# Mamba block, six-layer windowed-attention transformer and gated residual output

A Trainium2 kernel in raw Bass, and a series of changes to it. Each change is traced through the code, then its result is given.

`kernel_body` runs three phases: `mamba_phase` fills `XT` and `ST`, `transformer_phase` updates `XT` through six layers over eight batches, and `gate_phase` combines both with `xin` and stores the result. In the transformer phase every compute engine runs its own step function through `whole`: a "pro" step, a "first" step, a loop of "mid" steps, a "last" step and a "tail" step. The Tensor engine projects, transposes, scores and multiplies into PSUM banks; the Scalar and Vector engines evacuate these banks and do softmax and normalisation; the Pool engine scales `AB` and sets constants. Ordering between engines is by explicit semaphores; in this phase `val`, `base` and `prev` compute most of their counts from the event lists. The Vector engine also waits on its own `dve_link` after instructions whose results its next instruction reads.

## The inputs

The reference program's inputs, by name, type and shape:

~~~text
L0_attn_x: float32 [8, 256, 128]
L0_attn_rms_w: float32 [128]
L0_attn_in_W: float32 [128, 512]
L0_attn_in_b: float32 [512]
L0_attn_conv_w: float32 [256, 4]
L0_attn_conv_b: float32 [256]
L0_attn_A_log: float32 [256, 16]
L0_attn_dbc_W: float32 [256, 48]
L0_attn_dbc_b: float32 [48]
L0_attn_dup_W: float32 [16, 256]
L0_attn_dup_b: float32 [256]
L0_attn_out_W: float32 [256, 128]
L0_attn_out_b: float32 [128]
L0_ffn_Wqkv: float32 [6, 128, 3072]
L0_ffn_q_scale: float32 [6, 64]
L0_ffn_k_scale: float32 [6, 64]
L0_ffn_Wo: float32 [6, 1024, 128]
L0_ffn_ln_g: float32 [6, 128]
L0_ffn_ln_b: float32 [6, 128]
L0_ffn_W1: float32 [6, 128, 682]
L0_ffn_b1: float32 [6, 682]
L0_ffn_W2: float32 [6, 341, 128]
L0_ffn_b2: float32 [6, 128]
~~~

## The kernel

This version passes the check below. Parts that the changes do not touch are left out, as marked.

~~~python
from contextlib import ExitStack
import numpy as np
import concourse.bass as bass
from concourse import mybir
ALU = mybir.AluOpType
ACT = mybir.ActivationFunctionType
AX_X = mybir.AxisListType.X
F32 = mybir.dt.float32
BF16 = mybir.dt.bfloat16
P = 128
NB, SEQ, DM = 8, 256, 128
TILES = SEQ // P
DEPTH, HEADS, DH, WIN = 6, 16, 64, 32
INNER = HEADS * DH
GROUPS, GH = 4, 4
FFI = int(DM * 4 * 2 / 3)
FFC = [(0, 128), (128, 128), (256, FFI - 256)]
STEPS = DEPTH * NB
DI, NST, KC, DTR = 256, 16, 4, 16
DBLK = DI // P
NP_ = 4
PIECES = NST // NP_
QK_SCALE = 8.0
MASKED = -1e37
VH = DH + 1
MVEC = 10 + DBLK * (KC + NST)
NVEC = 9
QK = [f"QK{g}{t}" for g in range(4) for t in range(2)]
VS = [f"V{n}" for n in range(4)]
RING = {
# ... lines 31 to 37 left out
GT = [f"{g}{t}" for g in range(4) for t in range(2)]
TRS = ["00", "01", "10", "11", "MEANp", "20", "21", "30", "31"]
DVE_LINKS = {"pro": 3, "first": 15, "mid": 19, "last": 16, "tail": 4}
KINDS = ["pro", "first", "mid", "last", "tail"]
def _sub(lists, keep):
    return {k: [e for e in v if keep(e)] for k, v in lists.items()}
def _per(pro, first, mid, last, tail):
    return dict(zip(KINDS, (pro, first, mid, last, tail)))
TRALL = _per([], [x for x in TRS if x != "MEANp"], TRS, TRS, ["MEANp"])
ATT = _per([], GT, GT, GT, [])
GRP = _per([], list("0123"), list("0123"), list("0123"), [])
NXT = _per(QK, QK, QK, [], [])
EV = {
# ... lines 51 to 70 left out
def _len(x):
    return x if isinstance(x, int) else len(x)
def base(sem, kind, s):
    e = {k: _len(EV[sem][k]) for k in KINDS}
    if kind == "pro":
# ... lines 76 to 82 left out
    return b if kind == "last" else b + e["last"]
def val(sem, ev, kind, s):
    return base(sem, kind, s) + (EV[sem][kind].index(ev) + 1)
def prev(sem, ev, kind, s):
    p = {"first": "pro", "mid": "mid", "last": "mid", "tail": "last"}[kind]
    names = EV[sem][p]
    return base(sem, kind, s) - (len(names) - 1 - names.index(ev))
# ... lines 90 to 96 left out
class Memory:
    def __init__(self, nc, ctx):
        self.nc, self.ctx = nc, ctx
    def sb(self, name, shape, dt=F32):
        return self.ctx.enter_context(self.nc.sbuf_tensor(name, shape, dt))
    def sem(self, name):
        return self.ctx.enter_context(self.nc.semaphore(name))
def mamba_phase(nc, t, banks, ident, xin, XT, ST):
    NI = NB * TILES
    with ExitStack() as ctx:
# ... lines 107 to 128 left out
        XN = m.sb("XN", [P, NI, DM])
        HN = m.sb("HN", [P, NI, DM])
        HT = m.sb("HT", [P, NB, SEQ])
# ... lines 132 to 162 left out
        PJ, PC = 8, 7
# ... lines 164 to 169 left out
        SMALL_IN = 16 * len(loads)
        block = ctx.enter_context(nc.Block())
        @block.sync
        def _(sp):
            sp.dma_start(xin[:], t["x"].rearrange("b (i p) n -> p (b i) n", p=P)).then_inc(x_in, 16)
            for dst, src in loads:
                sp.dma_start(dst, src).then_inc(small_in, 16)
        @block.gpsimd
        def _(pool):
            pool.memset(XT[:, :, 0:1], 0.0).then_inc(zeroed, 1)
            pool.memset(x1p[:, :, 0:KC - 1], 0.0).then_inc(zeroed, 1)
        def pe_batch(pe, b, first):
            def unit(k):
                if k == 1 and not first:
                    pe.wait_ge(out_added, b)
                elif not (first and k < 2):
                    pe.wait_ge(proj_copied, b * PC + (k - 1 if k > 1 else 0))
                return proj[k % 2]
# ... lines 188 to 193 left out
            for c in range(DBLK):
                mm = pe.matmul(bk[0:DTR + 2 * NST, 0:SEQ], dbcW[:, c, :], x1s[:, c, :], start=c == 0, stop=c == 1)
            mm.then_inc(proj_full, 1)
            pe.wait_ge(proj_copied, b * PC + 5)
            for c in range(DBLK):
# ... lines 199 to 201 left out
            def rows(which, k, bks, full):
                for j in range(NP_):
                    mm = pe.matmul(bks[j // 2][:, (j % 2) * SEQ:(j % 2 + 1) * SEQ],
                                   sel[:, which * NST + k * NP_ + j, :], dbc[:], start=True, stop=True,
                                   skip_group_check=True)
                mm.then_inc(full, 1)
            for k in range(PIECES + 1):
                if k < PIECES:
# ... lines 210 to 215 left out
                if k > 0:
# ... lines 217 to 219 left out
                    for d in range(DBLK):
                        for j in range(NP_):
                            mm = pe.matmul(ybk[d][:, 0:SEQ], ident[:], hb[:, (k - 1) % 2, d, j, :],
                                           start=k == 1 and j == 0, stop=k == PIECES and j == NP_ - 1)
                    mm.then_inc(y_full, 1)
            bk = unit(7)
            pe.wait_ge(yg_done, DBLK * b + DBLK)
            for c in range(DBLK):
                mm = pe.matmul(bk[:, 0:SEQ], outW[:, c, :], yg[:, c, :], start=c == 0, stop=c == 1)
            mm.then_inc(proj_full, 1)
        @block.tensor
        def _(pe):
            pe.wait_ge(small_in, SMALL_IN)
            for n in range(8):
                pe.wait_ge(norm_done, n // 4 + 1)
                if n >= 2:
                    pe.wait_ge(tp_copied, n - 1)
                src = XN if n < 4 else HN
                for j in range(4):
                    mm = pe.transpose(proj[n % 2][:, j * P:(j + 1) * P], src[:, 4 * (n % 4) + j, :], ident[:])
                mm.then_inc(tp_full, 1)
            pe.wait_ge(tp_copied, 8)
            pe_batch(pe, 0, True)
            with pe.Fori(1, NB) as b:
                pe_batch(pe, b, False)
# ... lines 245 to 291 left out
        def _(act):
            act.wait_ge(small_in, SMALL_IN)
            act.activation(Aexp[:], Al, ACT.Exp).then_inc(aexp_done, 1)
            for k in range(2):
                act.wait_ge(var_done, k + 1)
                act.activation(lnv[:], var[:], ACT.Ln).then_inc(guess_done, 1)
                act.wait_ge(guess_done, 2 * k + 1)
                act.activation(guess[:], lnv[:], ACT.Exp, scale=-0.5).then_inc(guess_done, 1)
            for n in range(8):
                act.wait_ge(tp_full, n + 1)
                src = proj[n % 2][:].rearrange("p (b t) -> p b t", t=SEQ)
                i = n % 4
                if n < 4:
                    act.activation(XT[:, 2 * i:2 * i + 2, 1:SEQ + 1], src, ACT.Copy).then_inc(tp_copied, 1)
                else:
                    act.activation(HT[:, 2 * i:2 * i + 2, :], src, ACT.Identity, scale=rmsw).then_inc(tp_copied, 1)
            act_batch(act, 0, True)
            with act.Fori(1, NB) as b:
                act_batch(act, b, False)
        LINKS = (KC - 1) * DBLK + 4 * DBLK + DBLK + PIECES * DBLK
        def dve_batch(dve, b, first, before):
            count = [before]
            def link(ins):
                count[0] += 1
                ins.then_inc(dve_link, 1)
                dve.wait_ge(dve_link, b * LINKS + count[0])
# ... lines 318 to 330 left out
            for src, e, dst, e_done, done in ((cv, ce, x1s, cexp_done, x1_done), (gg, gx, gs, gexp_done, g_done)):
                for c in range(DBLK):
                    dve.wait_ge(e_done, DBLK * b + c + 1)
                    link(dve.tensor_scalar(den[:, c, :], e[:, c, :], 1.0, None, ALU.add))
                    link(dve.reciprocal(den[:, c, :], den[:, c, :]))
                    dve.tensor_tensor(dst[:, c, :], src[:, c, :], den[:, c, :], ALU.mult).then_inc(done, 1)
            for c in range(DBLK):
                dve.wait_ge(proj_copied, b * PC + 6 + c)
# ... lines 339 to 348 left out
            for k in range(PIECES):
# ... lines 350 to 362 left out
                for d in range(DBLK):
                    dve.wait_ge(b_free, n + 1)
                    flat = hb[:, k % 2, d].rearrange("p j t -> p (j t)")
                    dve.tensor_tensor_scan(flat, dA[:, k % 2, d].rearrange("p j t -> p (j t)"), flat, 0.0,
                                           ALU.mult, ALU.add).then_inc(scan_done, 1)
                dve.wait_ge(c_full, n + 1)
                for d in range(DBLK):
# ... lines 370 to 377 left out
            for c in range(DBLK):
                dve.wait_ge(g_done, DBLK * b + c + 1)
                dve.tensor_tensor(yg[:, c, :], ybk[c][:, 0:SEQ], gs[:, c, :], ALU.mult).then_inc(yg_done, 1)
            dve.wait_ge(proj_full, b * PJ + 8)
            dve.scalar_tensor_tensor(ST[:, b, :], proj[1][:, 0:SEQ], outb, XT[:, b, 1:SEQ + 1], ALU.add, ALU.add)\
# ... lines 383 to 385 left out
        def _(dve):
            count = [0]
            def link(ins):
                count[0] += 1
                ins.then_inc(dve_link, 1)
                dve.wait_ge(dve_link, count[0])
            def row(ap):
                return ap.rearrange("p (i o) -> p i o", o=1).broadcast_to([P, NI, DM])
            def rsqrt(k):
                dve.wait_ge(guess_done, 2 * k + 2)
                link(dve.tensor_tensor(newt[:], guess[:], guess[:], ALU.mult))
                link(dve.scalar_tensor_tensor(newt[:], newt[:], -0.5, var[:], ALU.mult, ALU.mult))
                link(dve.scalar_tensor_tensor(rstd[:], newt[:], 1.5, guess[:], ALU.add, ALU.mult))
            dve.wait_ge(x_in, 16)
            for i in range(NI):
                ins = dve.bn_stats(bst[:, i, :], xin[:, i, :])
            link(ins)
            for i in range(NI):
                ins = dve.bn_aggr(st2[:, i, :], bst[:, i, :])
            link(ins)
            dve.tensor_scalar(var[:], st2[:, :, 1], 1e-5, None, ALU.add).then_inc(var_done, 1)
            link(dve.tensor_copy(msq[:], st2[:, :, 0]))
            link(dve.tensor_tensor(XN[:], xin[:], row(msq[:]), ALU.subtract))
            dve.wait_ge(var_done, 1)
            rsqrt(0)
            dve.tensor_tensor(XN[:], XN[:], row(rstd[:]), ALU.mult).then_inc(norm_done, 1)
            dve.wait_ge(norm_done, 1)
            link(dve.tensor_tensor(HN[:], XN[:], XN[:], ALU.mult))
            link(dve.reduce_sum(msq[:], HN[:], AX_X))
            dve.tensor_scalar(var[:], msq[:], 1.0 / DM, 1e-6, ALU.mult, ALU.add).then_inc(var_done, 1)
            dve.wait_ge(var_done, 2)
            rsqrt(1)
            dve.tensor_tensor(HN[:], XN[:], row(rstd[:]), ALU.mult).then_inc(norm_done, 1)
            dve.wait_ge(aexp_done, 1)
            link(dve.tensor_scalar(Aneg[:], Aexp[:], -1.0, None, ALU.mult))
            dve.wait_ge(zeroed, 2)
            before = count[0]
            got = dve_batch(dve, 0, True, before)
            with dve.Fori(1, NB) as b:
                dve_batch(dve, b, False, before)
            assert got == LINKS, (got, LINKS)
def transformer_phase(nc, t, banks, scores_banks, ident, XT):
    with ExitStack() as ctx:
        m = Memory(nc, ctx)
        S = {name: m.sem(name) for name in EV}
# ... lines 431 to 440 left out
        xs = m.sb("xs", [P, SEQ])
        rt = m.sb("rt", [P, 2, TILES, 2, DH])
        sq = m.sb("sq", [P, 2, 512])
        qc = m.sb("qc", [P, 2, 512])
        qn = m.sb("qn", [P, 2, 512])
        AB = m.sb("AB", [P, 8, 512])
        ssq = m.sb("ssq", [P, 64])
        ssc = m.sb("ssc", [P, 64])
        lnq = m.sb("lnq", [P, 64])
        rs0 = m.sb("rs0", [P, 64])
        rs1 = m.sb("rs1", [P, 64])
        rinv = m.sb("rinv", [P, 64])
        qT = m.sb("qT", [P, 2, 2, SEQ])
        kT = m.sb("kT", [P, 2, 2, WIN + SEQ])
        V = m.sb("V", [P, TILES, HEADS, VH])
        mx = m.sb("mx", [P, 8])
        Pc = m.sb("Pc", [P, 2, 8, 2 * WIN])
        Pd = m.sb("Pd", [P, 2, 8, P])
        Pp = m.sb("Pp", [WIN, 2, GH, P])
        PT = m.sb("PT", [P, TILES, GH, P])
        PTp = m.sb("PTp", [P, GH, WIN])
        rden = m.sb("rden", [P, TILES, GH])
        On = m.sb("On", [P, TILES, INNER])
        OT = m.sb("OT", [P, 2 * GROUPS, SEQ])
        cur = m.sb("cur", [P, NVEC])
        xf = m.sb("xf", [P, SEQ])
        xc = m.sb("xc", [P, SEQ])
        sqx = m.sb("sqx", [P, SEQ])
        var = m.sb("fvar", [P, SEQ])
        lnx = m.sb("lnx", [P, SEQ])
        y0 = m.sb("y0", [P, SEQ])
        y1 = m.sb("y1", [P, SEQ])
        xy = m.sb("xy", [P, SEQ])
        xn = m.sb("xn", [P, SEQ])
        ge = m.sb("ge", [P, 3, SEQ])
        hh = m.sb("hh", [P, 3, SEQ])
        ebias = m.sb("ebias", [P, 1])
        ring, trb, sbk, ptb, ob = banks[0:2], banks[2], scores_banks, banks[5], banks[6:8]
        const_in, wqkv_in = m.sem("const_in"), m.sem("wqkv_in")
        wo_in, w1_in, w2_in = m.sem("wo_in"), m.sem("w1_in"), m.sem("w2_in")
        pool_set, act_link = m.sem("pool_set"), m.sem("act_link")
        POOL_SET = 7
        loads = [(identb[:], t["c_identb"]), (maskb[:], t["c_mask"]), (rot[:], t["c_rot"]),
                 (vecs[:], t["layer_vecs"]),
                 (qks[:, :, 0, :], t["q_scale"].partition_broadcast(P)),
                 (qks[:, :, 1, :], t["k_scale"].partition_broadcast(P))]
        CONST_IN = 16 * len(loads)
        block = ctx.enter_context(nc.Block())
        @block.sync
        def _(sp):
            def load_qkv(l, buf):
                w = t["Wqkv"][l]
                dst = wqkv[:, buf, 0:2 * INNER].rearrange("p (g c n) -> p g c n", g=GROUPS, c=2)
                for c in range(2):
                    sp.dma_start(dst[:, :, c, :], w[:, c * INNER:(c + 1) * INNER]
                                 .rearrange("p (g n) -> p g n", g=GROUPS)).then_inc(wqkv_in, 16)
                sp.dma_start(wqkv[:, buf, 2 * INNER:], w[:, 2 * INNER:]).then_inc(wqkv_in, 16)
            def load_wo(l):
                sp.dma_start(wo[:], t["Wo"][l].rearrange("(c p) n -> p c n", p=P)).then_inc(wo_in, 16)
            def load_ff(l):
                sp.dma_start(w1[:], t["W1"][l]).then_inc(w1_in, 16)
                sp.dma_start(w2[:, 0:2, :], t["W2"][l][0:2 * P, :].rearrange("(c p) n -> p c n", p=P))\
                  .then_inc(w2_in, 16)
                sp.dma_start(w2[0:FFI - 2 * P, 2, :], t["W2"][l][2 * P:FFI, :]).then_inc(w2_in, 16)
            load_qkv(0, 0)
            for dst, src in loads:
                sp.dma_start(dst, src).then_inc(const_in, 16)
            load_wo(0)
            load_ff(0)
            sp.wait_ge(wqkv_in, 48)
            load_qkv(1, 1)
            def reload(l):
                sp.wait_ge(S["ring_full"], val("ring_full", "WOp", "mid", l * NB))
                sp.wait_ge(wo_in, l * 16)
                load_wo(l)
                sp.wait_ge(S["ring_full"], val("ring_full", "W2p", "mid", l * NB))
                load_ff(l)
            for l in range(1, DEPTH):
                reload(l)
                if l < DEPTH - 1:
                    sp.wait_ge(wqkv_in, (l + 1) * 48)
                    load_qkv(l + 1, (l + 1) % 2)
        def pe_step(pe, kind, s):
# ... lines 524 to 556 left out
            def tr(g, tl):
# ... lines 558 to 565 left out
                for c in range(4):
                    mm = pe.transpose(trb[:, c * P:(c + 1) * P], AB[:, 2 * g + tl, c * P:(c + 1) * P], ident[:])
                mm.then_inc(S["tr_full"], 1)
            def scores(g):
                pe.wait_ge(S["tr_act"], val("tr_act", f"{g}1", kind, s))
                if g > 0:
                    pe.wait_ge(S["sub_done"], val("sub_done", f"{g - 1}", kind, s))
                elif kind != "first":
                    pe.wait_ge(S["sub_done"], base("sub_done", kind, s))
                for odd in range(2):
                    pe.matmul(sbk[:, odd, 0:2 * TILES * 2 * WIN], identb[:], maskb[:], start=True, stop=False,
                              skip_group_check=True)
                for tl in range(TILES):
                    for c in range(2):
                        for w in range(4):
                            tok, col = tl * P + w * WIN, (2 * tl + c) * 2 * WIN
                            for odd in range(2):
                                p0 = DH * odd
                                mm = pe.matmul(sbk[w * WIN:(w + 1) * WIN, odd, col:col + 2 * WIN],
                                               qT[p0:p0 + DH, g % 2, c, tok:tok + WIN],
                                               kT[p0:p0 + DH, g % 2, c, tok:tok + 2 * WIN],
                                               start=False, stop=True, skip_group_check=True)
                mm.then_inc(S["s_full"], 1)
            def ptr(g, tl):
                if tl == 0:
                    pe.wait_ge(S["exp_done"], val("exp_done", f"{g}", kind, s))
                if tl == 1:
                    pe.wait_ge(S["pt_act"], val("pt_act", f"{g}0", kind, s))
                elif g > 0:
                    pe.wait_ge(S["pt_act"], val("pt_act", f"{g - 1}1", kind, s))
                elif kind != "first":
                    pe.wait_ge(S["pt_act"], base("pt_act", kind, s))
                if tl == 1:
                    if g > 0:
                        pe.wait_ge(S["o_done"], val("o_done", f"{g - 1}1", kind, s))
                    elif kind != "first":
                        pe.wait_ge(S["o_done"], base("o_done", kind, s))
                for h in range(GH):
                    mm = pe.transpose(ptb[:, h * P:(h + 1) * P], Pd[:, g % 2, 4 * (h // 2) + 2 * tl + h % 2, :],
                                      ident[:])
                if tl == 1:
                    for h in range(GH):
                        mm = pe.transpose(ob[1][:, 3 * P + h * WIN:3 * P + (h + 1) * WIN], Pp[:, g % 2, h, :],
                                          ident[0:WIN, 0:WIN])
                mm.then_inc(S["pt_full"], 1)
            def ov(g, tl):
                pe.wait_ge(S["pt_act"], val("pt_act", f"{g}{tl}", kind, s))
                if tl == 0:
                    if g > 0:
                        pe.wait_ge(S["o_done"], val("o_done", f"{g - 1}0", kind, s))
                    else:
                        pe.wait_ge(S["ring_act"], prev("ring_act", "V3", kind, s))
                for h in range(GH):
                    o = ob[tl][:, h * VH:(h + 1) * VH]
                    at = 2 * (h % 2) + h // 2
                    mm = pe.matmul(o, PT[:, tl, at, :], V[:, tl, g * GH + h, :], start=True, stop=tl == 0,
                                   skip_group_check=True)
                    if tl == 1:
                        mm = pe.matmul(ob[1][0:WIN, h * VH:(h + 1) * VH], PTp[:, at, :], V[:, 0, g * GH + h, :],
                                       start=False, stop=True, skip_group_check=True)
                mm.then_inc(S["o_full"], 1)
            def ot(g, ev):
                bk = ring_unit(ev)
                f = prev if ev.endswith("p") else val
                pe.wait_ge(S["o_done"], f("o_done", f"{g}1", kind, s))
                for c in range(2):
                    for tl in range(TILES):
                        mm = pe.transpose(bk[:, (2 * c + tl) * P:(2 * c + tl + 1) * P],
                                          On[:, tl, (2 * g + c) * P:(2 * g + c + 1) * P], ident[:])
                mm.then_inc(S["ring_full"], 1)
            def w_out():
                bk = ring_unit("WOp")
                pe.wait_ge(S["ring_act"], val("ring_act", "OT3p", kind, s))
                pe.wait_ge(wo_in, layer_p * 16 + 16)
                for k in range(2 * GROUPS):
                    mm = pe.matmul(bk[:, 0:SEQ], wo[:, k, :], OT[:, k, :], start=k == 0, stop=k == 2 * GROUPS - 1)
                mm.then_inc(S["ring_full"], 1)
            def mean_x():
                if kind == "tail":
# ... lines 645 to 647 left out
                pe.wait_ge(S["xf_done"], val("xf_done", "xf", kind, s))
                pe.matmul(trb[:, 0:SEQ], mean[:], xf[:], start=True, stop=True).then_inc(S["tr_full"], 1)
            def var_x():
                bk = ring_unit("VARp")
                pe.wait_ge(S["sqx_done"], val("sqx_done", "sqx", kind, s))
                pe.matmul(bk[:, 0:SEQ], mean[:], sqx[:], start=True, stop=True).then_inc(S["ring_full"], 1)
            def w_1():
                for c, (f0, n) in enumerate(FFC):
# ... lines 656 to 659 left out
                    for h in range(2):
                        mm = pe.matmul(bk[0:n, h * SEQ:(h + 1) * SEQ], w1[:, h * FFI + f0:h * FFI + f0 + n], xn[:],
                                       start=True, stop=True, skip_group_check=True)
                    mm.then_inc(S["ring_full"], 1)
            def w_2():
                bk = ring_unit("W2p")
                pe.wait_ge(S["ring_dve"], val("ring_dve", "W1cp", kind, s))
                pe.wait_ge(w2_in, layer_p * 32 + 32)
                for c, (f0, n) in enumerate(FFC):
                    mm = pe.matmul(bk[:, 0:SEQ], w2[0:n, c, :], hh[0:n, c, :], start=c == 0, stop=c == 2)
                mm.then_inc(S["ring_full"], 1)
            if kind == "pro":
                for g in range(GROUPS):
# ... lines 673 to 677 left out
            if kind == "tail":
# ... lines 679 to 683 left out
                w_2()
                return
            for k in range(5):
                if k == 0 and ffp:
                    ot(3, "OT3p")
                if k < 4:
                    tr(k, 0)
                    if nxt and k < 3:
                        qk(k, 0)
                    tr(k, 1)
                    if nxt and k < 3:
                        qk(k, 1)
                elif nxt:
                    qk(3, 0)
                    qk(3, 1)
                if ffp and k < 4:
                    (w_out, mean_x, w_1, w_2)[k]()
                if k > 0:
                    ptr(k - 1, 0)
                if k < 4:
                    scores(k)
                if k > 0 and k < 4:
                    ptr(k - 1, 1)
                    ov(k - 1, 0)
                    ov(k - 1, 1)
                    if ffp and k == 1:
                        var_x()
                    if k >= 2:
                        ot(k - 2, f"OT{k - 2}")
            ot(2, "OT2")
            ptr(3, 1)
            ov(3, 0)
            ov(3, 1)
            if nxt:
                for n in range(4):
                    v(n)
        def act_step(act, kind, s):
            nxt, ffp = kind in ("pro", "first", "mid"), kind in ("mid", "last", "tail")
            b_next = 0 if kind == "pro" else (s + 1) % NB
            b_prev = None if kind in ("pro", "first") else (s - 1) % NB
            def ring_in(ev):
                act.wait_ge(S["ring_full"], val("ring_full", ev, kind, s))
                return ring[ring_bank(ev, kind)]
            def shifted(dst, b, done):
                act.activation(dst[0:DM // 2, :], XT[0:DM // 2, b, 1:SEQ + 1], ACT.Copy)
                act.activation(dst[DM // 2:, :], XT[DM // 2:, b, 0:SEQ], ACT.Copy).then_inc(done, 1)
# ... lines 730 to 735 left out
            def make_xf():
                act.wait_ge(S["ring_dve"], val("ring_dve", "WOp", kind, s))
                shifted(xf, b_prev, S["xf_done"])
# ... lines 739 to 794 left out
            def guess(ev, src, ln, dst, **kw):
                act.wait_ge(S["norm_in"], val("norm_in", ev, kind, s))
                act.activation(ln[:], src[:], ACT.Ln, **kw).then_inc(act_link, 1)
                n = {"pro": 0, "first": 1, "mid": 2, "last": 2, "tail": 2}[kind]
                order = 1 if ev == "VARp" or kind in ("pro", "first") else 2
                before = {"pro": 0, "first": 1, "last": 2 + 2 * (STEPS - 2), "tail": 3 + 2 * (STEPS - 2)}
                start = 2 * s if kind == "mid" else before[kind]
                act.wait_ge(act_link, start + order)
                if ev == "NRM":
                    act.activation(dst[:], ln[:], ACT.Exp, scale=-0.5, bias=ebias[:]).then_inc(S["norm_exp"], 1)
                else:
                    act.activation(dst[:], ln[:], ACT.Exp, scale=-0.5).then_inc(S["norm_exp"], 1)
            def square_x():
                act.wait_ge(S["xc_done"], val("xc_done", "xc", kind, s))
                act.activation(sqx[:], xc[:], ACT.Square).then_inc(S["sqx_done"], 1)
            def affine():
                act.wait_ge(S["xy_done"], val("xy_done", "xy", kind, s))
                act.activation(xn[:], xy[:], ACT.Identity, scale=cur[:, 0:1], bias=cur[:, 1:2])\
                   .then_inc(S["xn_done"], 1)
# ... lines 814 to 866 left out
        def dve_step(dve, kind, s):
# ... lines 868 to 871 left out
            links = [0]
            def link(ins):
                links[0] += 1
                ins.then_inc(S["dve_link"], 1)
                dve.wait_ge(S["dve_link"], base("dve_link", kind, s) + links[0])
            def ring_in(ev):
                dve.wait_ge(S["ring_full"], val("ring_full", ev, kind, s))
                return ring[ring_bank(ev, kind)]
# ... lines 880 to 886 left out
            def qk(g, tl):
# ... lines 888 to 895 left out
                elif kind != "pro":
                    dve.wait_ge(S["ab_done"], prev("ab_done", QK[6 + i], kind, s))
                src = bk[:].rearrange("p (c h d) -> p c h d", c=2, h=GH)
                for z, dst in ((0, qc), (1, qn)):
                    tb = rt[:, z, tl].rearrange("p c (o d) -> p c o d", o=1).broadcast_to([P, 2, GH, DH])
                    ins = dve.tensor_tensor(dst[:, tl, :].rearrange("p (c h d) -> p c h d", c=2, h=GH), src, tb,
                                            ALU.mult)
                ins.then_inc(S["ring_dve"], 1)
            def softmax(g):
                dve.wait_ge(S["s_full"], val("s_full", f"{g}", kind, s))
                src = sbk[:, :, 0:4 * 2 * WIN].rearrange("p o (h j) -> p o h j", h=4)
                dst = Pc[:, g % 2, :, :].rearrange("p (o h) j -> p o h j", o=2)
                link(dve.reduce_max(mx[:].rearrange("p (o h) -> p o h", o=2), src, AX_X))
                if g >= 2:
                    dve.wait_ge(S["exp_done"], val("exp_done", f"{g - 2}", kind, s))
                elif kind != "first":
                    dve.wait_ge(S["exp_done"], prev("exp_done", f"{g + 2}", kind, s))
                dve.tensor_tensor(dst, src, mx[:].rearrange("p (o h e) -> p o h e", o=2, e=1)
                                  .broadcast_to([P, 2, 4, 2 * WIN]),
                                  ALU.subtract).then_inc(S["sub_done"], 1)
            def norm_o(g, tl):
                dve.wait_ge(S["o_full"], val("o_full", f"{g}{tl}", kind, s))
                o = ob[tl][:, 0:GH * VH].rearrange("p (h d) -> p h d", h=GH)
                link(dve.reciprocal(rden[:, tl, :], o[:, :, DH]))
                if g == 0 and ffp and tl == 0:
                    dve.wait_ge(S["ring_full"], val("ring_full", "OT3p", kind, s))
                dve.tensor_tensor(On[:, tl, g * GH * DH:(g + 1) * GH * DH].rearrange("p (h d) -> p h d", h=GH),
                                  o[:, :, 0:DH],
                                  rden[:, tl, :].rearrange("p (h o) -> p h o", o=1).broadcast_to([P, GH, DH]), ALU.mult)\
                   .then_inc(S["o_done"], 1)
            def newton(ev, v, y, tmp, out, done):
                dve.wait_ge(S["norm_exp"], val("norm_exp", ev, kind, s))
                link(dve.tensor_tensor(tmp[:], y[:], y[:], ALU.mult))
                link(dve.scalar_tensor_tensor(tmp[:], tmp[:], -0.5, v[:], ALU.mult, ALU.mult))
                ins = dve.scalar_tensor_tensor(out[:], tmp[:], 1.5, y[:], ALU.add, ALU.mult)
                if done is None:
                    link(ins)
                else:
                    ins.then_inc(done, 1)
            def norm_qk_in():
                dve.wait_ge(S["ssq_done"], val("ssq_done", "QK31", kind, s))
                dve.tensor_scalar(ssc[:], ssq[:], 1e-24, None, ALU.max).then_inc(S["norm_in"], 1)
            def norm_qk():
                if kind != "pro":
                    dve.wait_ge(S["r_done"], base("r_done", kind, s))
                newton("NRM", ssc, rs0, rs1, rinv, S["rinv_done"])
            def res_attention():
                bk = ring_in("WOp")
                x = XT[:, b_prev, 1:SEQ + 1]
                dve.tensor_tensor(x, bk[:, 0:SEQ], x, ALU.add).then_inc(S["ring_dve"], 1)
            def center():
                dve.wait_ge(S["tr_full"], val("tr_full", "MEANp", kind, s))
                dve.tensor_tensor(xc[:], xf[:], trb[:, 0:SEQ], ALU.subtract).then_inc(S["xc_done"], 1)
                dve.wait_ge(S["xc_done"], val("xc_done", "xc", kind, s))
                dve.sem_inc(S["tr_dve"], 1)
            def var_in():
                bk = ring_in("VARp")
                dve.tensor_scalar(var[:], bk[:, 0:SEQ], 1e-5, None, ALU.add).then_inc(S["norm_in"], 1)
                dve.wait_ge(S["norm_in"], val("norm_in", "VARp", kind, s))
                dve.sem_inc(S["ring_dve"], 1)
            def norm_x():
                newton("VARp", var, y0, y1, y1, None)
                dve.tensor_tensor(xy[:], xc[:], y1[:], ALU.mult).then_inc(S["xy_done"], 1)
            def gate():
                for c, (f0, n) in enumerate(FFC):
                    bk = ring_in(f"W1{'abc'[c]}p")
                    dve.wait_ge(S["ring_act"], val("ring_act", f"W1{'abc'[c]}p", kind, s))
                    dve.scalar_tensor_tensor(hh[0:n, c, :], bk[0:n, 0:SEQ], cur[0:n, 3 + c:4 + c], ge[0:n, c, :],
                                             ALU.add, ALU.mult).then_inc(S["ring_dve"], 1)
            def res_ff():
                bk = ring_in("W2p")
                x = XT[:, b_prev, 1:SEQ + 1]
                dve.scalar_tensor_tensor(x, bk[:, 0:SEQ], cur[:, 2:3], x, ALU.add, ALU.add)\
                   .then_inc(S["ring_dve"], 1)
# ... lines 970 to 1016 left out
        def pool_step(pool, kind, s):
# ... lines 1018 to 1029 left out
            def normalise():
                pool.wait_ge(S["rinv_done"], val("rinv_done", "NRM", kind, s))
                pool.wait_ge(S["ab_done"], val("ab_done", "QK31", kind, s))
                for i in range(8):
                    o = AB[:, i, :].rearrange("p (h d) -> p h d", d=DH)
                    r = rinv[:, 8 * i:8 * i + 8].rearrange("p (h o) -> p h o", o=1).broadcast_to([P, 8, DH])
                    pool.tensor_tensor(o, o, r, ALU.mult).then_inc(S["r_done"], 1)
            if kind in ("first", "mid"):
                for k in range(3):
# ... lines 1039 to 1047 left out
        def whole(eng, step):
            step(eng, "pro", None)
            step(eng, "first", 0)
            with eng.Fori(1, STEPS - 1) as s:
                step(eng, "mid", s)
            step(eng, "last", STEPS - 1)
            step(eng, "tail", STEPS)
        @block.gpsimd
        def _(pool):
            pool.memset(mean[:], 1.0 / DM).then_inc(pool_set, 1)
            pool.memset(ebias[:], 8.0 * float(np.log(2.0))).then_inc(pool_set, 1)
            pool.memset(kT[:, :, :, 0:WIN], 0.0).then_inc(pool_set, 1)
            pool.memset(V[:, :, :, DH:], 1.0).then_inc(pool_set, 1)
            pool.memset(Pd[:, 0], 0.0).then_inc(pool_set, 1)
            pool.memset(Pd[:, 1], 0.0).then_inc(pool_set, 1)
            pool.memset(Pp[:], 0.0).then_inc(pool_set, 1)
            whole(pool, pool_step)
        @block.tensor
        def _(pe):
            pe.wait_ge(const_in, CONST_IN)
            pe.wait_ge(pool_set, POOL_SET)
            whole(pe, pe_step)
        @block.scalar
        def _(act):
            act.wait_ge(pool_set, POOL_SET)
            whole(act, act_step)
        @block.vector
        def _(dve):
            dve.wait_ge(const_in, CONST_IN)
            whole(dve, dve_step)
def gate_phase(nc, t, banks, ident, xin, XT, ST):
    with ExitStack() as ctx:
        m = Memory(nc, ctx)
        CH = NB // 2
        e = m.sb("g_exp", [P, 2, 2, SEQ])
        r = m.sb("g_den", [P, 2, 2, SEQ])
        pr = m.sb("g_prod", [P, 2, 2, SEQ])
        out = m.sb("g_out", [P, 2, 4, DM])
        e_done, link_s, p_done = m.sem("g_e_done"), m.sem("g_link"), m.sem("g_p_done")
        t_full, o_done, stored = m.sem("g_t_full"), m.sem("g_o_done"), m.sem("stored")
        block = ctx.enter_context(nc.Block())
        @block.scalar
        def _(act):
            for c in range(CH):
                if c >= 2:
                    act.wait_ge(link_s, 3 * (c - 2) + 1)
                act.activation(e[:, c % 2], XT[:, 2 * c:2 * c + 2, 1:], ACT.Exp, scale=-1.0).then_inc(e_done, 1)
        @block.vector
        def _(dve):
            def link(ins, n):
                ins.then_inc(link_s, 1)
                dve.wait_ge(link_s, n)
            for c in range(CH):
                dve.wait_ge(e_done, c + 1)
                link(dve.tensor_scalar(r[:, c % 2], e[:, c % 2], 1.0, None, ALU.add), 3 * c + 1)
                link(dve.reciprocal(r[:, c % 2], r[:, c % 2]), 3 * c + 2)
                link(dve.tensor_tensor(r[:, c % 2], r[:, c % 2], XT[:, 2 * c:2 * c + 2, 1:], ALU.mult), 3 * c + 3)
                if c >= 2:
                    dve.wait_ge(t_full, c - 1)
                dve.tensor_tensor(pr[:, c % 2], r[:, c % 2], ST[:, 2 * c:2 * c + 2, :], ALU.mult).then_inc(p_done, 1)
                dve.wait_ge(t_full, c + 1)
                if c >= 2:
                    dve.wait_ge(stored, 16 * (c - 1))
                dve.tensor_tensor(out[:, c % 2], banks[c % 2][:].rearrange("p (i n) -> p i n", n=DM),
                                  xin[:, 4 * c:4 * c + 4, :], ALU.add).then_inc(o_done, 1)
        @block.tensor
        def _(pe):
            for c in range(CH):
                pe.wait_ge(p_done, c + 1)
                if c >= 2:
                    pe.wait_ge(o_done, c - 1)
                for j in range(4):
                    mm = pe.transpose(banks[c % 2][:, j * P:(j + 1) * P],
                                      pr[:, c % 2, j // 2, (j % 2) * P:(j % 2 + 1) * P], ident[:])
                mm.then_inc(t_full, 1)
        @block.sync
        def _(sp):
            dst = t["out"].rearrange("b (i p) n -> p (b i) n", p=P)
            for c in range(CH):
                sp.wait_ge(o_done, c + 1)
                if c >= 1:
                    sp.wait_ge(stored, 16 * c)
                sp.dma_start(dst[:, 4 * c:4 * c + 4, :], out[:, c % 2]).then_inc(stored, 16)
            sp.wait_ge(stored, 16 * CH)
def kernel_body(nc, t):
    with ExitStack() as ctx:
        m = Memory(nc, ctx)
        ident = m.sb("ident", [P, P])
        xin = m.sb("xin", [P, NB * TILES, DM])
        XT = m.sb("XT", [P, NB, SEQ + 1])
        ST = m.sb("ST", [P, NB, SEQ])
        low = [ctx.enter_context(nc.psum_tensor(f"bank{i}", [P, 512], F32)) for i in range(3)]
        pair = ctx.enter_context(nc.psum_tensor("bank34", [P, 2, 512], F32))
        high = [ctx.enter_context(nc.psum_tensor(f"bank{i}", [P, 512], F32)) for i in range(5, 8)]
        banks = [b[:] for b in low] + [pair[:, 0], pair[:, 1]] + [b[:] for b in high]
        mamba_phase(nc, t, banks, ident, xin, XT, ST)
        transformer_phase(nc, t, banks, pair, ident, XT)
        gate_phase(nc, t, banks, ident, xin, XT, ST)
def constants():
    import ml_dtypes
    f = np.float32
    n = SEQ
    half = np.arange(0, DH, 2, dtype=f)
    inv_freq = (f(1.0) / np.power(f(10000.0), half / f(DH))).astype(f)
    tok = np.arange(n, dtype=f)
    fr = (tok[:, None] * inv_freq[None, :]).astype(f)
    fr = np.concatenate([fr, fr], -1)
    base_scale = (half + f(0.4 * DH)) / f(1.4 * DH)
    power = (tok - f(n // 2)) / f(WIN // 2)
    scale = np.power(base_scale[None, :], power[:, None]).astype(f)
    scale = np.concatenate([scale, scale], -1)
    cos, sin = np.cos(fr).astype(f), np.sin(fr).astype(f)
    sin = np.concatenate([sin[:, :DH // 2], -sin[:, DH // 2:]], -1)
    tab = np.zeros((P, 2, TILES, 2, DH), f)
    for c, sc in enumerate((scale, (f(1.0) / scale).astype(f))):
        for z, tr in enumerate((cos, sin)):
            tab[:, z, :, c, :] = (tr * sc).astype(f).reshape(TILES, P, DH).transpose(1, 0, 2)
    mask = np.zeros((P, TILES, GH // 2, 2 * WIN), f)
    i, j = np.arange(P)[:, None] % WIN, np.arange(2 * WIN)[None, :]
    bad = (j < i) | (j > i + WIN)
    mask[:] = np.where(bad, f(MASKED), f(0))[:, None, None, :]
    mask[0:WIN, 0, :, 0:WIN] = MASKED
    K = DTR + 2 * NST
    sel = np.zeros((K, 2 * NST, P), f)
    for r in range(2 * NST):
        sel[DTR + r, r, :] = 1.0
    return {"c_ident": np.eye(P, dtype=f), "c_identb": np.eye(P, dtype=f).astype(ml_dtypes.bfloat16),
            "c_mask": mask.reshape(P, -1).astype(ml_dtypes.bfloat16), "c_rot": tab, "c_sel": sel}
_INS = {"x": "L0_attn_x", "rms_w": "L0_attn_rms_w", "in_W": "L0_attn_in_W", "in_b": "L0_attn_in_b",
        "conv_w": "L0_attn_conv_w", "conv_b": "L0_attn_conv_b", "A_log": "L0_attn_A_log",
        "dbc_W": "L0_attn_dbc_W", "dbc_b": "L0_attn_dbc_b", "dup_W": "L0_attn_dup_W", "dup_b": "L0_attn_dup_b",
        "out_W": "L0_attn_out_W", "out_b": "L0_attn_out_b", "Wqkv": "L0_ffn_Wqkv", "q_scale": "L0_ffn_q_scale",
        "k_scale": "L0_ffn_k_scale", "Wo": "L0_ffn_Wo", "ln_g": "L0_ffn_ln_g", "ln_b": "L0_ffn_ln_b",
        "W1": "L0_ffn_W1", "b1": "L0_ffn_b1", "W2": "L0_ffn_W2", "b2": "L0_ffn_b2"}
def mamba_vectors(g):
    def cols(a):
        return a.reshape(-1, P, *a.shape[1:]).swapaxes(0, 1).reshape(P, -1)
    return np.concatenate([cols(g[n]) for n in ("in_b", "conv_b", "dup_b", "out_b", "rms_w", "conv_w", "A_log")], 1)
def layer_vectors(g):
    v = np.zeros((P, DEPTH, NVEC), np.float32)
    for k, name in enumerate(("ln_g", "ln_b", "b2")):
        v[:, :, k] = g[name].T
    for c, (f0, n) in enumerate(FFC):
        for h in range(2):
            v[:n, :, 3 + 3 * h + c] = g["b1"][:, h * FFI + f0:h * FFI + f0 + n].T
    return v
PACKED = ("in_b", "conv_b", "dup_b", "out_b", "rms_w", "conv_w", "A_log", "ln_g", "ln_b", "b2", "b1")
def kernel(**inputs):
    import concourse.bacc as _bacc
    from concourse.bass_utils import run_bass_kernel_spmd as _run
    nc = _bacc.Bacc("TRN2", target_bir_lowering=False, num_devices=1)
    arrays, t = {}, {}
    given = {short: np.ascontiguousarray(inputs[name]) for short, name in _INS.items()}
    laid = {k: a for k, a in given.items() if k not in PACKED}
    laid["dbc_b"] = given["dbc_b"].reshape(-1, 1)
    laid["mamba_vecs"], laid["layer_vecs"] = mamba_vectors(given), layer_vectors(given)
    for short, a in {**laid, **constants()}.items():
        a = np.ascontiguousarray(a)
        arrays[f"in_{short}"] = a
        t[short] = nc.dram_tensor(f"in_{short}", a.shape, mybir.dt.from_np(a.dtype), kind="ExternalInput").ap()
    t["out"] = nc.dram_tensor("out_0", given["x"].shape, F32, kind="ExternalOutput").ap()
# ... lines 1209 to 1212 left out
~~~

## The check

Each version is built for the chip and then run in the instruction-level simulator with its race detector on. The run must end, and the outputs must be finite and agree with the reference within bounds. A version can fail by a data race (a PSUM bank conflict among them), a semaphore race, a deadlock, NaN or inf, wrong values, a read of memory that it has not written, or a refusal by the build. The simulator fills memory that was never written with NaN and refuses most reads of bytes that still belong to an earlier tile.

## Change 1, to the kernel above

~~~diff
--- before.py
+++ after.py
@@ -459,7 +459,7 @@
         Pp = m.sb("Pp", [WIN, 2, GH, P])
         PT = m.sb("PT", [P, TILES, GH, P])
         PTp = m.sb("PTp", [P, GH, WIN])
-        rden = m.sb("rden", [P, TILES, GH])
+        rden = m.sb("rden", [P, GH])
         On = m.sb("On", [P, TILES, INNER])
         OT = m.sb("OT", [P, 2 * GROUPS, SEQ])
         cur = m.sb("cur", [P, NVEC])
@@ -916,12 +916,12 @@
             def norm_o(g, tl):
                 dve.wait_ge(S["o_full"], val("o_full", f"{g}{tl}", kind, s))
                 o = ob[tl][:, 0:GH * VH].rearrange("p (h d) -> p h d", h=GH)
-                link(dve.reciprocal(rden[:, tl, :], o[:, :, DH]))
+                link(dve.reciprocal(rden[:], o[:, :, DH]))
                 if g == 0 and ffp and tl == 0:
                     dve.wait_ge(S["ring_full"], val("ring_full", "OT3p", kind, s))
                 dve.tensor_tensor(On[:, tl, g * GH * DH:(g + 1) * GH * DH].rearrange("p (h d) -> p h d", h=GH),
                                   o[:, :, 0:DH],
-                                  rden[:, tl, :].rearrange("p (h o) -> p h o", o=1).broadcast_to([P, GH, DH]), ALU.mult)\
+                                  rden[:].rearrange("p (h o) -> p h o", o=1).broadcast_to([P, GH, DH]), ALU.mult)\
                    .then_inc(S["o_done"], 1)
             def newton(ev, v, y, tmp, out, done):
                 dve.wait_ge(S["norm_exp"], val("norm_exp", ev, kind, s))
~~~

The change shrinks `rden` from one slice per `tl` to a single `[P, GH]` buffer that every `norm_o` call writes and reads. Two things are to be checked: whether each `reciprocal` writes `rden` only after the previous call's `tensor_tensor` has finished reading it, and whether each `tensor_tensor` reads the `rden` values that its own call's `reciprocal` wrote.

`norm_o` waits on `o_full` for its own event, runs `reciprocal` into `rden` under `link`, and then runs the `tensor_tensor` that reads `rden` and increments only `o_done`. Take group 0 of the "first" step. `ov(0, 0)` gives the first `o_full` and `ov(0, 1)` the second. `ov` with `tl == 1` waits only on `pt_act`, and in `ptr(0, 1)` both `g > 0` and `kind != "first"` are false, so it waits on no `o_done`.

The second `o_full` can therefore arrive while the `tensor_tensor` of "00" still reads `rden`. The `reciprocal` of "01" then writes the same four columns. The `dve_link` wait inside "00" covers that call's `reciprocal`, not the `tensor_tensor` behind it. The Trainium skill, page "VectorE: DVE Perf Modes", calls the drain between operations a start-to-start gap and not a fence for data.

Inside one call, `link` makes the Vector engine wait for the `reciprocal` before the `tensor_tensor`, so that read follows its own write. Between the two calls the write after the read has no order, which is a data race on `rden`.

Verdict: it fails with a data race.

Result: the version failed with a data race.

~~~text
RaceCondition: Single-core race (core 0)
WRITE(rden) without proper synchronization with prior op READ(rden) which is DVE instruction #713, but this WRITE is only synchronized with DVE instructions through #712.
Prior Instruction I-3443 : DVE TensorTensor wait:S[dve_link]>=7 out=[dt.float32@On_set:[[2048, 128], [1, 256]]] in=[dt.float32@bank6_set:[[512, 128], [65, 4], [1, 64]], dt.float32@rden_set:[[4, 128], [1, 4], [0, 64]]] op=AluOpType.mult  update:S[o_done]++1
Current Instruction I-3445 : DVE Reciprocal wait:S[o_full]>=2 out=[dt.float32@rden_set:[[4, 128], [1, 4]]] in=[dt.float32@bank7_set+64:[[512, 128], [65, 4]]]  update:S[dve_link]++1
~~~

## Change 2, to the kernel above

~~~diff
--- before.py
+++ after.py
@@ -478,9 +478,9 @@
         ring, trb, sbk, ptb, ob = banks[0:2], banks[2], scores_banks, banks[5], banks[6:8]
         const_in, wqkv_in = m.sem("const_in"), m.sem("wqkv_in")
         wo_in, w1_in, w2_in = m.sem("wo_in"), m.sem("w1_in"), m.sem("w2_in")
-        pool_set, act_link = m.sem("pool_set"), m.sem("act_link")
+        pool_set, mask_set, act_link = m.sem("pool_set"), m.sem("mask_set"), m.sem("act_link")
         POOL_SET = 7
-        loads = [(identb[:], t["c_identb"]), (maskb[:], t["c_mask"]), (rot[:], t["c_rot"]),
+        loads = [(xy[:], t["c_mask"]), (rot[:], t["c_rot"]),
                  (vecs[:], t["layer_vecs"]),
                  (qks[:, :, 0, :], t["q_scale"].partition_broadcast(P)),
                  (qks[:, :, 1, :], t["k_scale"].partition_broadcast(P))]
@@ -1066,6 +1066,7 @@
         def _(pe):
             pe.wait_ge(const_in, CONST_IN)
             pe.wait_ge(pool_set, POOL_SET)
+            pe.wait_ge(mask_set, 1)
             whole(pe, pe_step)
         @block.scalar
         def _(act):
@@ -1074,6 +1075,8 @@
         @block.vector
         def _(dve):
             dve.wait_ge(const_in, CONST_IN)
+            dve.tensor_copy(maskb[:], xy[:])
+            dve.tensor_copy(identb[:], ident[:]).then_inc(mask_set, 1)
             whole(dve, dve_step)
 def gate_phase(nc, t, banks, ident, xin, XT, ST):
     with ExitStack() as ctx:
@@ -1144,7 +1147,6 @@
         transformer_phase(nc, t, banks, pair, ident, XT)
         gate_phase(nc, t, banks, ident, xin, XT, ST)
 def constants():
-    import ml_dtypes
     f = np.float32
     n = SEQ
     half = np.arange(0, DH, 2, dtype=f)
@@ -1171,8 +1173,7 @@
     sel = np.zeros((K, 2 * NST, P), f)
     for r in range(2 * NST):
         sel[DTR + r, r, :] = 1.0
-    return {"c_ident": np.eye(P, dtype=f), "c_identb": np.eye(P, dtype=f).astype(ml_dtypes.bfloat16),
-            "c_mask": mask.reshape(P, -1).astype(ml_dtypes.bfloat16), "c_rot": tab, "c_sel": sel}
+    return {"c_ident": np.eye(P, dtype=f), "c_mask": mask.reshape(P, -1), "c_rot": tab, "c_sel": sel}
 _INS = {"x": "L0_attn_x", "rms_w": "L0_attn_rms_w", "in_W": "L0_attn_in_W", "in_b": "L0_attn_in_b",
         "conv_w": "L0_attn_conv_w", "conv_b": "L0_attn_conv_b", "A_log": "L0_attn_A_log",
         "dbc_W": "L0_attn_dbc_W", "dbc_b": "L0_attn_dbc_b", "dup_W": "L0_attn_dup_W", "dup_b": "L0_attn_dup_b",
~~~

The change loads an fp32 `c_mask` into `xy`, and the Vector engine then fills `maskb` from `xy` and `identb` from `ident`, signalling `mask_set` to the Tensor engine. Two things are to be checked: whether the one `mask_set` increment, on the `identb` copy, also guarantees that `maskb` is written, and whether `xy` keeps the mask until the `maskb` copy has read it.

`loads` has five entries, so `CONST_IN` is 80, and `dve.wait_ge(const_in, CONST_IN)` passes once all five have landed, `xy` included. The Vector engine then issues the `maskb` copy and behind it the `identb` copy with the increment. The Trainium skill, page "PSUM — Partial Sum Buffer", states that the VectorE queue is strict FIFO and that an increment attached to an engine instruction fires on its completion. The `identb` copy goes through the same pipe behind the `maskb` copy, so one increment stands for both. `pe.wait_ge(mask_set, 1)` stands before `whole(pe, pe_step)`, hence before every `scores`.

`xy` is `[P, SEQ]`, 256 fp32 columns, and `c_mask` has 2 * 2 * 64 = 256. `norm_x` overwrites `xy` on the same engine, after `newton` has waited for the "VARp" event of `norm_exp`. The Scalar engine raises that event after `norm_in` from `var_in`, which waits for `ring_full` from `var_x`. The Tensor engine reaches `var_x` only past `mask_set`, so the mask has been read by then.

Verdict: it passes the check.

Result: the version passed the check.

## Change 3, on top of change 2

~~~diff
--- before.py
+++ after.py
@@ -1066,7 +1066,6 @@
         def _(pe):
             pe.wait_ge(const_in, CONST_IN)
             pe.wait_ge(pool_set, POOL_SET)
-            pe.wait_ge(mask_set, 1)
             whole(pe, pe_step)
         @block.scalar
         def _(act):
~~~

The change removes the Tensor engine's wait on `mask_set`, while the Vector engine still writes `maskb` and `identb` and still increments the semaphore. Two things are to be checked: whether the waits ahead of the first mask matmul in `scores` order it after both copies, and whether the Vector increments on that path imply completion of the `maskb` copy, which carries no increment.

`whole` runs "pro" and then "first" on each engine, and the first mask matmul stands in `scores(0)` of "first", behind `pe.wait_ge(S["tr_act"], val("tr_act", f"{g}1", kind, s))`. `tr_act` is the Scalar engine's count for the transposes. That engine enters "first" only past its "pro" step, which holds one `guess`: the `before` table starts "first" at one `act_link`. `guess` opens with `act.wait_ge(S["norm_in"], val("norm_in", ev, kind, s))`. Both `norm_qk_in` and `var_in`, which increment `norm_in`, run on the Vector engine inside `whole`, behind the two copies. The order is copies, `norm_in`, `guess`, `tr_act`, `scores(0)`.

The increment in "pro" sits on the `tensor_scalar` of `norm_qk_in`. By the Trainium skill, page "PSUM — Partial Sum Buffer", the VectorE queue is strict FIFO and an attached increment fires on completion. That `tensor_scalar` follows the `maskb` copy through the same pipe, so its increment implies that the copy is done, although the copy carries none. `mask_set` still rises to 1 and holds up no engine. `xy` stays safe as well: `norm_x` waits for a `norm_exp` that follows the `norm_in` increment of `var_in`, which the Vector engine issues behind the `maskb` copy.

Verdict: it passes the check.

Result: the version passed the check.

## Change 4, on top of change 3

~~~diff
--- before.py
+++ after.py
@@ -1074,8 +1074,6 @@
         @block.vector
         def _(dve):
             dve.wait_ge(const_in, CONST_IN)
-            dve.tensor_copy(maskb[:], xy[:])
-            dve.tensor_copy(identb[:], ident[:]).then_inc(mask_set, 1)
             whole(dve, dve_step)
 def gate_phase(nc, t, banks, ident, xin, XT, ST):
     with ExitStack() as ctx:
~~~

The change deletes the two Vector copies into `maskb` and `identb`, including the `mask_set` increment, and leaves the load of `c_mask` into `xy`. Two things are to be checked: whether `identb` and `maskb` hold written values when the first matmuls of `scores` read them, and whether no remaining instruction waits on `mask_set`.

The version it starts from fills `maskb` and `identb` by the two Vector copies. The five entries of `loads` go to `xy`, `rot`, `vecs` and the two halves of `qks`, and the seven Pool memsets go to `mean`, `ebias`, `kT`, `V`, `Pd` twice and `Pp`. With the copies gone, `const_in` at 80 shows that `xy` holds the mask and shows nothing about `identb`.

In the "first" step `scores(0)` issues a matmul with `identb[:]` as stationary operand and `maskb[:]` as moving operand. `mamba_phase` gave up its SBUF when its `ExitStack` closed, and the tensors of `transformer_phase` take that space over. The bytes of `identb` have had no write in this phase, so they still belong to an earlier tensor when they are read. `maskb` has the same fault, but the stationary operand is loaded before the moving one streams, so `identb` is met first.

The Tensor engine starts with waits on `const_in` and `pool_set` alone, and its wait on `mask_set` is already absent. It is not parked, and it reaches the read of unwritten memory.

Verdict: it reads memory that it has not written, or goes out of bounds.

Result: the version read memory that it had not written, or went out of bounds.

~~~text
RuntimeError: Attempt to read data for sbuf tensor identb (id: 48) accessed memory that's potentially conflicting with
  - sel (line 101, 
~~~

## Change 5, to the kernel above

~~~diff
--- before.py
+++ after.py
@@ -617,11 +617,10 @@
                         pe.wait_ge(S["ring_act"], prev("ring_act", "V3", kind, s))
                 for h in range(GH):
                     o = ob[tl][:, h * VH:(h + 1) * VH]
-                    at = 2 * (h % 2) + h // 2
-                    mm = pe.matmul(o, PT[:, tl, at, :], V[:, tl, g * GH + h, :], start=True, stop=tl == 0,
+                    mm = pe.matmul(o, PT[:, tl, h, :], V[:, tl, g * GH + h, :], start=True, stop=tl == 0,
                                    skip_group_check=True)
                     if tl == 1:
-                        mm = pe.matmul(ob[1][0:WIN, h * VH:(h + 1) * VH], PTp[:, at, :], V[:, 0, g * GH + h, :],
+                        mm = pe.matmul(ob[1][0:WIN, h * VH:(h + 1) * VH], PTp[:, h, :], V[:, 0, g * GH + h, :],
                                        start=False, stop=True, skip_group_check=True)
                 mm.then_inc(S["o_full"], 1)
             def ot(g, ev):
@@ -700,10 +699,10 @@
                     (w_out, mean_x, w_1, w_2)[k]()
                 if k > 0:
                     ptr(k - 1, 0)
+                    ptr(k - 1, 1)
                 if k < 4:
                     scores(k)
                 if k > 0 and k < 4:
-                    ptr(k - 1, 1)
                     ov(k - 1, 0)
                     ov(k - 1, 1)
                     if ffp and k == 1:
@@ -711,7 +710,6 @@
                     if k >= 2:
                         ot(k - 2, f"OT{k - 2}")
             ot(2, "OT2")
-            ptr(3, 1)
             ov(3, 0)
             ov(3, 1)
             if nxt:
~~~

The change makes `ov` index `PT` and `PTp` by `h` instead of `at`, and issues `ptr(k - 1, 1)` directly after `ptr(k - 1, 0)`, ahead of `scores(k)`. Two things are to be checked: whether slot `h` of `PT` and `PTp` holds the head that `V` is indexed with, and whether the waits of the earlier `ptr(k - 1, 1)` can be met without `scores(k)`.

`scores` puts bank `odd`, column block `2 * tl + c`, from the half `p0 = DH * odd` of pair `c`, which is head 2c + odd of the group. `softmax` lays this out as slot 4 * odd + 2 * tl + c. `ptr` transposes slot `4 * (h // 2) + 2 * tl + h % 2` into columns `h * P`, so its position `h` has odd = h // 2 and c = h % 2. Positions 0, 1, 2, 3 therefore hold heads 0, 2, 1, 3, the order that `at = 2 * (h % 2) + h // 2` undoes. With the index `h`, head 1 takes the probabilities of head 2 and head 2 those of head 1, while `V[:, tl, g * GH + h, :]` still follows the true head. `PTp` is indexed in the same wrong way.

`ptr(k - 1, 1)` waits on `pt_act` for `ptr(k - 1, 0)` and, for k of 2 or more, on `o_done` for the output of `ov(k - 2, 1)`. The Tensor engine has issued both of these by then, so neither event needs the output of `scores(k)`; the order in which the Scalar and Vector engines serve them stands in lines left out.

Two of the four heads in every group are weighted with another head's softmax, in all six layers. The output is finite and wrong.

Verdict: it gives wrong values.

Result: the version gave wrong values.

~~~text
output 0 (8, 256, 128): relative error 1.085e-01 (under 2e-2 is asked for); farthest at (6, 143, 116): -23.026670455932617 for -41.921142578125
~~~
